# Two-layer tree-routed leaf-FFN attention with a recurrent scan mixer between layers

A Trainium2 kernel in raw Bass, and a series of changes to it. Each change is traced through the code, then its result is given.

The kernel keeps eight batches in the SBUF tensor `X` and runs two groups of four through route, leaves, attention, mixer, then route, leaves, attention again. `route` normalises rows, picks one of 16 leaves for each of three trees and scatters rows to DRAM tensors `xs`; `leaves` runs the two-layer network of each 128-row slot into `ys`; `attention` gathers `q`, `k` and `v` rows back and adds a softmax attention to `X`; `mixer` adds a gated recurrence computed with scans. Python generators fill one instruction list per engine, and a cost-driven loop interleaves the two groups while `held` keeps each part to one group at a time. Order between engines comes only from tokens, a semaphore and a value, that are passed to `Queue.wait` and kept in places such as the `free` lists of slots. The lists are replayed on the engines at the end, and the sync queue then waits for the output DMAs.

## The inputs

The reference program's inputs, by name, type and shape:

~~~text
L0_attn_x: float32 [8, 1024, 128]
L0_attn_W_q: float32 [512, 128]
L0_attn_W_k: float32 [512, 128]
L0_attn_W_v: float32 [128, 128]
L0_attn_W_alpha_w: float32 [512, 128]
L0_attn_W_alpha_b: float32 [512]
L0_attn_W_o: float32 [128, 128]
L0_ffn_q_node_w: float32 [15, 128]
L0_ffn_q_node_b: float32 [15]
L0_ffn_q_w1: float32 [16, 128, 64]
L0_ffn_q_b1: float32 [16, 64]
L0_ffn_q_w2: float32 [16, 64, 128]
L0_ffn_q_b2: float32 [16, 128]
L0_ffn_k_node_w: float32 [15, 128]
L0_ffn_k_node_b: float32 [15]
L0_ffn_k_w1: float32 [16, 128, 64]
L0_ffn_k_b1: float32 [16, 64]
L0_ffn_k_w2: float32 [16, 64, 128]
L0_ffn_k_b2: float32 [16, 128]
L0_ffn_v_node_w: float32 [15, 128]
L0_ffn_v_node_b: float32 [15]
L0_ffn_v_w1: float32 [16, 128, 64]
L0_ffn_v_b1: float32 [16, 64]
L0_ffn_v_w2: float32 [16, 64, 128]
L0_ffn_v_b2: float32 [16, 128]
~~~

## The kernel

This version passes the check below.

~~~python
from contextlib import ExitStack
import concourse.bass as bass
from concourse import mybir
P = 128
D = 128
S = 1024
NB = 8
GB = 4
NG = NB // GB
TB = S // P
NT = GB * TB
NF = 3
NL = 16
FL = NF * NL
HID = 64
NN = NL - 1
SLOTS = -(-(NT + NL - 1) // 4) * 4
QUADS = SLOTS // 4
WCOL = 196
H = 8
DH = 64
HD = H * DH
GH = GB * H
LN_EPS = 1e-5
EPS = 1e-8
ATT_SCALE = 1.0 / float(D) ** 0.5
MIX_SCALE = 1.0 / float(DH) ** 0.5
FAR = -1.0e30
ALU = mybir.AluOpType
ACT = mybir.ActivationFunctionType
F32 = mybir.dt.float32
F32R = mybir.dt.float32r
BF16 = mybir.dt.bfloat16
I32 = mybir.dt.int32
AX_X = mybir.AxisListType.X
C_ID = 0
C_NEGL = C_ID + P
C_RST = C_NEGL + P
C_THR = C_RST + FL * NT
C_RST16 = C_THR + NT
C_SLOT = C_RST16 + FL
C_F16 = C_SLOT + 1
C_SEL = C_F16 + NF
C_END = C_SEL + GH
class Queue:
    def __init__(self, name, sem):
        self.name, self.sem, self.count, self.items, self.seen = name, sem, 0, [], {}
    def wait(self, *tokens):
        for t in tokens:
            if t is None:
                continue
            if isinstance(t, list):
                self.wait(*t)
                continue
            sem, value = t
            if self.seen.get(sem.name, 0) < value:
                self.seen[sem.name] = value
                self.items.append(lambda e, s=sem, v=value: e.wait_ge(s, v))
    def do(self, fn, *waits):
        self.wait(*waits)
        self.count += 1
        self.items.append(lambda e, f=fn, s=self.sem: f(e).then_inc(s, 1))
        return (self.sem, self.count)
    def quiet(self, fn, *waits):
        self.wait(*waits)
        self.items.append(lambda e, f=fn: f(e))
    def dma(self, fn, flow, *waits):
        self.wait(*waits)
        sem, value = flow.step()
        self.items.append(lambda e, f=fn, s=sem: f(e).then_inc(s, 16))
        return (sem, value)
class Flow:
    def __init__(self, sems):
        self.sems, self.n = sems, 0
    def step(self):
        k = self.n
        self.n += 1
        return self.sems[k % len(self.sems)], 16 * (k // len(self.sems) + 1)
class Slot:
    def __init__(self, ap):
        self.ap, self.free = ap, []
class Ring:
    def __init__(self, slots):
        self.slots, self.n = slots, 0
    def take(self):
        s = self.slots[self.n % len(self.slots)]
        self.n += 1
        return s
def build_kernel(nc, io):
    ctx = ExitStack()
    def sb(name, shape, dt):
        return ctx.enter_context(nc.sbuf_tensor(name, shape, dt))
    def sem(name):
        return ctx.enter_context(nc.semaphore(name))
    def flow(name, n):
        return Flow([sem(f"{name}{i}") for i in range(n)])
    PE = Queue("tensor", sem("s_pe"))
    AC = Queue("scalar", sem("s_act"))
    VE = Queue("vector", sem("s_dve"))
    PO = Queue("gpsimd", sem("s_pool"))
    SP = Queue("sync", sem("s_sp"))
    pairs = [ctx.enter_context(nc.psum_tensor(f"pair{i}", [P, 2, 512], F32)) for i in range(2)]
    singles = [ctx.enter_context(nc.psum_tensor(f"one{i}", [P, 512], F32)) for i in range(4)]
    pair_ring = Ring([Slot(t) for t in pairs])
    bank_ring = Ring([Slot(t) for t in singles])
    xs = {(g, f): nc.dram_tensor(f"xs{g}{f}", [SLOTS * P, D], F32, kind="Internal").ap() for g in range(NG) for f in range(NF)}
    ys = {(g, f): nc.dram_tensor(f"ys{g}{f}", [SLOTS * P, D], F32, kind="Internal").ap() for g in range(NG) for f in range(NF)}
    cst = sb("cst", [P, C_END - FL * NT], F32)
    rst = sb("rst", [P, FL * NT], BF16)
    negl = sb("negl", [P, P], BF16)
    ones = sb("ones", [P, P], BF16)
    sel = sb("sel", [2 * GH, GH], F32R)
    nodew = sb("nodew", [P, NF * NN], F32)
    nodeb = sb("nodeb", [P, NF * NN], F32)
    wq_h = sb("wq_h", [P, 3 * HD], F32R)
    wq_l = sb("wq_l", [P, 3 * HD], F32R)
    wv_h = sb("wv_h", [P, D], F32R)
    wv_l = sb("wv_l", [P, D], F32R)
    wo = sb("wo", [P, D], F32)
    ab_h = sb("ab_h", [1, HD], F32R)
    ab_l = sb("ab_l", [1, HD], F32R)
    one_r = sb("one_r", [1, P], F32R)
    def cc(c, n):
        c = c if c < C_RST else c - FL * NT
        return cst[:, c:c + n]
    ident = cc(C_ID, P)
    X = sb("X", [P, NB * TB, D], F32)
    x_tok = [None] * (NB * TB)
    XH = sb("XH", [P, NT, D], F32)
    xh_free = []
    scr = sb("scr", [P, FL * NT], F32)
    oh = sb("oh", [P, FL * NT], BF16)
    cum = sb("cum", [P, FL * NT], BF16)
    pl = sb("pl", [P, NT * NF, 14], BF16)
    stats = sb("stats", [P, TB, 6], F32)
    mv = sb("mv", [P, TB, 2], F32)
    rstd = sb("rstd", [P, 3 * TB], F32)
    sm = sb("sm", [P, 8, FL], F32)
    posf = sb("posf", [P, NT], F32)
    pos = [sb(f"pos{g}", [P, NF, NT], I32) for g in range(NG)]
    leaf = [sb(f"leaf{g}", [SLOTS, NF], I32) for g in range(NG)]
    xq_ring = Ring([Slot(sb(f"xq{i}", [P, 4, D], F32)) for i in range(3)])
    w_ring = Ring([Slot(sb(f"wl{i}", [P, 4, WCOL], F32)) for i in range(3)])
    xt_ring = Ring([Slot(sb(f"xt{i}", [P, 4, P], F32)) for i in range(2)])
    hid_ring = Ring([Slot(sb(f"hid{i}", [HID + 1, 4, P], F32)) for i in range(2)])
    yo_ring = Ring([Slot(sb(f"yo{i}", [P, 4, D], F32)) for i in range(2)])
    raw_ring = Ring([Slot(sb(f"raw{i}", [P, D], F32)) for i in range(6)])
    v_ring = Ring([Slot(sb(f"v{i}", [P, TB, D], F32)) for i in range(2)])
    qk = {(n, p): Slot(sb(f"{n}{p}", [P, S], F32R)) for n in "qk" for p in "hl"}
    pr_ring = Ring([Slot(sb(f"pr{i}", [P, S], F32)) for i in range(1)])
    pt_ring = Ring([Slot(sb(f"pt{i}", [P, 4, P], F32)) for i in range(3)])
    st_ring = Ring([Slot(sb(f"st{i}", [P, 4], F32)) for i in range(4)])
    mt_h = Slot(sb("mt_h", [P, 512], F32R))
    mt_l = Slot(sb("mt_l", [P, 512], F32R))
    xm = Slot(sb("xm", [P, 4, D], F32))
    m_st = sb("m_st", [P, 4, 6], F32)
    m_mv = sb("m_mv", [P, 4, 2], F32)
    m_rs = sb("m_rs", [P, 12], F32)
    pr_b = Slot(sb("pr_b", [P, HD], F32))
    sp_ring = Ring([Slot(sb(f"sp{i}", [P, HD], F32)) for i in range(2)])
    tok_a = Slot(sb("tok_a", [P, TB, GH], F32))
    tok_b = Slot(sb("tok_b", [P, TB, GH], F32))
    vt = Slot(sb("vt", [P, GB, S], F32))
    wu_free = []
    wu = [sb(f"wu{i}", [2 * GH, S], F32R) for i in range(2)]
    uv_ring = Ring([Slot(sb(f"uv{i}", [P, S], F32)) for i in range(2)])
    yh_ring = Ring([Slot(sb(f"yh{i}", [P, S], F32)) for i in range(1)])
    ysum = Slot(sb("ysum", [P, S], F32))
    seq_slots = [uv_ring.slots[0], uv_ring.slots[1], yh_ring.slots[0], ysum]
    sa, sbb, smx, sl = (s.ap[0:GH] for s in seq_slots)
    f_in = flow("f_in", 1)
    f_const = flow("f_const", 1)
    f_zero = flow("f_zero", 1)
    f_out = flow("f_out", 1)
    f_xq = flow("f_xq", 3)
    f_w = [flow(f"f_w{j}_", 3) for j in range(4)]
    f_y = flow("f_y", 2)
    f_sc = {(g, f): flow(f"f_sc{g}{f}", 1) for g in range(NG) for f in range(NF)}
    f_raw = flow("f_raw", 6)
    f_v = flow("f_v", 2)
    def setup():
        xq0 = xq_ring.slots[0].ap
        v0 = v_ring.slots[0].ap.rearrange("p t d -> p (t d)")
        v1 = v_ring.slots[1].ap.rearrange("p t d -> p (t d)")
        for c0, n, dst in ((0, C_RST, 0), (C_THR, C_END - C_THR, C_RST)):
            c = SP.dma(lambda e, c0=c0, n=n, dst=dst: e.dma_start(cst[:, dst:dst + n], io["cst"][:, c0:c0 + n]), f_const)
        c = SP.dma(lambda e: e.dma_start(nodew[:], io["nodew"]), f_const)
        c = SP.dma(lambda e: e.dma_start(nodeb[:], io["nodeb"].partition_broadcast(P)), f_const)
        xv = io["x"].rearrange("b (t p) d -> p (b t) d", p=P)
        for b in range(NB):
            t = SP.dma(lambda e, b=b: e.dma_start(X[:, b * TB:(b + 1) * TB, :], xv[:, b * TB:(b + 1) * TB, :]), in_flows[b])
            for i in range(TB):
                x_tok[b * TB + i] = [t]
            if b == 0:
                c = SP.dma(lambda e: e.dma_start(scr[:], io["cst"][:, C_RST:C_THR]), f_const)
                c = SP.dma(lambda e: e.dma_start(wo[:], io["wo"]), f_const)
                c = SP.dma(lambda e: e.dma_start(xq0[:, 0, :], io["wv"]), f_const)
                c = SP.dma(lambda e: e.dma_start(xq0[0:1, 1:4, :].rearrange("p a b -> p (a b)")[:, 0:384],
                                                 io["alpha_b"][:, 0:384]), f_const)
                c = SP.dma(lambda e: e.dma_start(xq_ring.slots[1].ap[0:1, 0, :], io["alpha_b"][:, 384:512]), f_const)
                c = SP.dma(lambda e: e.dma_start(v0, io["wqka"][:, 0:1024]), f_const)
                c = SP.dma(lambda e: e.dma_start(v1[:, 0:512], io["wqka"][:, 1024:1536]), f_const)
        t0 = VE.do(lambda e: e.memset(uv_ring.slots[0].ap[:], 0.0))
        for r in hid_ring.slots:
            r.free = [PO.do(lambda e, r=r: e.memset(r.ap[HID:HID + 1], 1.0))]
        VE.do(lambda e: e.memset(ones[:], 1.0))
        zsrc = uv_ring.slots[0].ap
        for gf in xs:
            zv = xs[gf].rearrange("(n p r) d -> n p (r d)", p=P, r=8)
            for n in range(SLOTS // 8):
                z = AC.dma(lambda e, n=n, zv=zv: e.dma_start(zv[n], zsrc[:]), f_zero, t0)
        uv_ring.slots[0].free = [z]
        V = VE.do
        V(lambda e: e.tensor_copy(negl[:], cc(C_NEGL, P)), c)
        V(lambda e: e.tensor_copy(rst[:], scr[:]))
        V(lambda e: e.tensor_copy(sel[:], cst[0:2 * GH, C_SEL - FL * NT:C_SEL - FL * NT + GH]))
        V(lambda e: e.memset(one_r[:].bitcast(F32), 1.0))
        last = None
        for hi, lo, src in ((wv_h[:], wv_l[:], xq0[:, 0, :]),
                            (ab_h[:, 0:384], ab_l[:, 0:384], xq0[0:1, 1:4, :].rearrange("p a b -> p (a b)")),
                            (ab_h[:, 384:512], ab_l[:, 384:512], xq_ring.slots[1].ap[0:1, 0, :]),
                            (wq_h[:, 0:1024], wq_l[:, 0:1024], v0),
                            (wq_h[:, 1024:1536], wq_l[:, 1024:1536], v1[:, 0:512])):
            a = V(lambda e, hi=hi, src=src: e.tensor_copy(hi, src))
            last = V(lambda e, hi=hi, lo=lo, src=src: e.tensor_tensor(lo, src, hi.bitcast(F32), ALU.subtract), a)
        for s in xq_ring.slots + v_ring.slots:
            s.free = [last]
        return z, c, last
    in_flows = [flow(f"f_in{b}_", 1) for b in range(NB)]
    zeroed, _, ready = setup()
    out_dram = io["out"].rearrange("b (t p) d -> p (b t) d", p=P)
    def norm(tiles, dst, st_t, mv_t, rs_t, free, src_tok):
        n = len(tiles)
        for j, i in enumerate(tiles):
            a = VE.do(lambda e, j=j, i=i: e.bn_stats(st_t[:, j, :], X[:, i, :]), *src_tok[i])
        for j in range(n):
            a = VE.do(lambda e, j=j: e.bn_aggr(mv_t[:, j, :], st_t[:, j, :]), a)
        r0, ve, w = rs_t[:, 0:n], rs_t[:, n:2 * n], rs_t[:, 2 * n:3 * n]
        a = VE.do(lambda e: e.tensor_scalar(ve, mv_t[:, 0:n, 1], LN_EPS, None, ALU.add), a)
        a = AC.do(lambda e: e.activation(r0, ve, ACT.Ln), a)
        a = AC.do(lambda e: e.activation(r0, r0, ACT.Exp, scale=-0.5), a)
        a = VE.do(lambda e: e.tensor_tensor(w, r0, r0, ALU.mult), a)
        a = VE.do(lambda e: e.tensor_tensor(w, w, ve, ALU.mult), a)
        a = VE.do(lambda e: e.tensor_scalar(w, w, -0.5, 1.5, ALU.mult, ALU.add), a)
        a = VE.do(lambda e: e.tensor_tensor(r0, r0, w, ALU.mult), a)
        VE.wait(*free)
        for j, i in enumerate(tiles):
            t = VE.do(lambda e, j=j, i=i: e.tensor_scalar(dst[j], X[:, i, :], mv_t[:, j, 0:1], rs_t[:, j:j + 1],
                                                          ALU.subtract, ALU.mult), a)
        return t
    sc_done = {}
    def route(g):
        for hb in range(GB):
            tiles = [g * NT + hb * TB + j for j in range(TB)]
            dst = [XH[:, hb * TB + j, :] for j in range(TB)]
            t = norm(tiles, dst, stats, mv, rstd, xh_free, x_tok)
            if hb == GB - 1:
                del xh_free[:]
            score = bank_ring.take()
            for q in range(2):
                bank = bank_ring.take()
                if bank is score:
                    raise ValueError("bank in use")
                for j in range(4):
                    i = hb * TB + q * 4 + j
                    a = PE.do(lambda e, j=j, i=i, bank=bank: e.transpose(bank.ap[:, j * P:(j + 1) * P], XH[:, i, :], ident),
                              t, bank.free, ready)
                xt = xt_ring.take()
                a = AC.do(lambda e, xt=xt, bank=bank: e.copy(xt.ap[:].rearrange("p a b -> p (a b)"), bank.ap[:]), a, xt.free)
                bank.free = [a]
                for j in range(4):
                    k = q * 4 + j
                    s = PE.do(lambda e, j=j, k=k, xt=xt, score=score: e.matmul(score.ap[:, k * 45:k * 45 + 45], xt.ap[:, j, :], nodew[:],
                                                                  start=True, stop=True), a, score.free)
                xt.free = [s]
            nbc = nodeb[:].unsqueeze(1).to_broadcast([P, TB, NF * NN])
            dst = scr[:, hb * TB * 45:(hb + 1) * TB * 45].rearrange("p (t n) -> p t n", n=45)
            s = VE.do(lambda e, dst=dst, score=score, nbc=nbc: e.tensor_tensor(
                dst, score.ap[:, 0:360].rearrange("p (t n) -> p t n", n=45), nbc, ALU.add), s)
            score.free = [s]
            yield 6.0
        n45 = NT * 45
        a = VE.do(lambda e: e.tensor_scalar(scr[:, 0:n45], scr[:, 0:n45], 0.0, None, ALU.is_ge), s)
        bits = scr[:, 0:n45].rearrange("p (m n) -> p m n", n=NN)
        V = VE.do
        a1 = V(lambda e: e.tensor_copy(pl[:, :, 1], bits[:, :, 0]), a)
        a = V(lambda e: e.tensor_scalar(pl[:, :, 0], bits[:, :, 0], -1.0, 1.0, ALU.mult, ALU.add), a)
        prev = pl[:, :, 0:2]
        off = 2
        for lev in (1, 2):
            n = 2 ** lev
            cur = pl[:, :, off:off + 2 * n].rearrange("p m (i two) -> p m i two", two=2)
            a = V(lambda e, cur=cur, prev=prev, n=n: e.tensor_tensor(cur[:, :, :, 1], prev, bits[:, :, n - 1:2 * n - 1],
                                                                     ALU.mult), a, a1)
            a = V(lambda e, cur=cur, prev=prev: e.tensor_tensor(cur[:, :, :, 0], prev, cur[:, :, :, 1], ALU.subtract), a)
            prev = pl[:, :, off:off + 2 * n]
            off += 2 * n
        ohv = oh[:].rearrange("p (f l two i) -> p f l two i", f=NF, two=2, i=NT)
        p4 = prev.rearrange("p (i f) l -> p f l i", f=NF)
        b4 = bits[:, :, 7:15].rearrange("p (i f) l -> p f l i", f=NF)
        for f in range(NF):
            a1 = V(lambda e, f=f: e.tensor_tensor(ohv[:, f, :, 1, :], p4[:, f], b4[:, f], ALU.mult), a)
            a2 = V(lambda e, f=f: e.tensor_tensor(ohv[:, f, :, 0, :], p4[:, f], ohv[:, f, :, 1, :], ALU.subtract), a1)
        a = V(lambda e: e.tensor_tensor_scan(cum[:], rst[:], oh[:], 0.0, ALU.mult, ALU.add), a2)
        tot = bank_ring.take()
        c3 = cum[:].rearrange("p (c i) -> p c i", i=NT)
        t = PE.do(lambda e: e.matmul(tot.ap[:, 0:FL], ones[:], c3[:, :, NT - 1], start=True, stop=True), a, tot.free)
        m, ci, base, nn = sm[:, 0, :], sm[:, 1, :], sm[:, 2, :], sm[:, 3, :]
        t = V(lambda e: e.tensor_copy(nn, tot.ap[:, 0:FL]), t)
        tot.free = [t]
        big = scr[:].rearrange("p (c i) -> p c i", i=NT)
        thr = cc(C_THR, NT).unsqueeze(1).to_broadcast([P, FL, NT])
        t = V(lambda e: e.tensor_tensor(big, nn.unsqueeze(2).to_broadcast([P, FL, NT]), thr, ALU.is_gt), t, a)
        t = V(lambda e: e.reduce_sum(m, big, AX_X), t)
        t = V(lambda e: e.tensor_tensor_scan(ci, cc(C_RST16, FL), m, 0.0, ALU.mult, ALU.add), t)
        t = V(lambda e: e.tensor_tensor(base, ci, m, ALU.subtract), t)
        t = V(lambda e: e.tensor_scalar(base, base, float(P), None, ALU.mult), t)
        c16 = sm[0:SLOTS, 4, :]
        l3 = sm[0:SLOTS, 5, 0:NF]
        u = V(lambda e: e.tensor_scalar(c16, ci[0:SLOTS], cc(C_SLOT, 1)[0:SLOTS], None, ALU.is_le), t)
        u = V(lambda e: e.reduce_sum(l3, c16.rearrange("p (f l) -> p f l", f=NF), AX_X), u)
        u = V(lambda e: e.scalar_tensor_tensor(l3, l3, float(NL - 1), cc(C_F16, NF)[0:SLOTS], ALU.min, ALU.add), u)
        u = V(lambda e: e.tensor_copy(leaf[g][:], l3), u)
        yield 8.0
        for f in FORDER:
            bank = bank_ring.take()
            sl_ = slice(f * NL * NT, (f + 1) * NL * NT)
            PE.do(lambda e, bank=bank, sl_=sl_: e.matmul(bank.ap[:], negl[:], oh[:, sl_], start=True, stop=False), a, bank.free)
            r = PE.do(lambda e, bank=bank, sl_=sl_: e.matmul(bank.ap[:], ones[:], cum[:, sl_], start=False, stop=True))
            w = scr[:, sl_].rearrange("p (l i) -> p l i", i=NT)
            bb = base[:, f * NL:(f + 1) * NL].unsqueeze(2).to_broadcast([P, NL, NT])
            r = V(lambda e, bank=bank, w=w, bb=bb: e.tensor_tensor(w, bank.ap[:].rearrange("p (l i) -> p l i", i=NT), bb,
                                                                   ALU.add), r, t)
            bank.free = [r]
            r = V(lambda e, w=w, sl_=sl_: e.tensor_tensor(w, w, oh[:, sl_].rearrange("p (l i) -> p l i", i=NT), ALU.mult), r)
            r = V(lambda e, w=w: e.reduce_sum(posf[:], w.rearrange("p l i -> p i l"), AX_X), r)
            r = V(lambda e, f=f: e.tensor_copy(pos[g][:, f, :], posf[:]), r)
            for i in range(NT):
                tk = PO.dma(lambda e, f=f, i=i: e.indirect_dma_start(
                    xs[g, f], bass.IndirectOffsetOnAxis(ap=pos[g][:, f, i:i + 1], axis=0), XH[:, i, :], None),
                    f_sc[g, f], r, zeroed)
            sc_done[g, f] = tk
            xh_free.append(tk)
            yield 3.0
        leaf_tok[g] = u
    leaf_tok = {}
    FORDER = (1, 0, 2)
    y_done = {}
    y_last = [None]
    def leaves(g):
        todo = [(f, u) for f in FORDER for u in range(QUADS)]
        n = len(todo)
        st = {}
        def load(k):
            f, u = todo[k]
            c0 = u * 4 * P
            x = xq_ring.take()
            w = w_ring.take()
            tx = SP.dma(lambda e, x=x: e.dma_start(x.ap[:], xs[g, f][c0:c0 + 4 * P].rearrange("(t p) d -> p t d", p=P)),
                        f_xq, x.free, sc_done[g, f])
            tw = []
            for j in range(4):
                def go(e, j=j, w=w):
                    r = e.value_load(leaf[g][u * 4 + j:u * 4 + j + 1, f:f + 1], min_val=0, max_val=FL - 1)
                    return e.dma_start(w.ap[:, j, :], io["wp"][bass.ds(r, 1)].rearrange("o p c -> p (o c)"))
                tw.append(SP.dma(go, f_w[j], w.free, leaf_tok[g]))
            st[k] = (x, tx, w, tw)
        def turn(k):
            x, tx, w, tw = st[k]
            bank = bank_ring.take()
            for j in range(4):
                a = PE.do(lambda e, j=j: e.transpose(bank.ap[:, j * P:(j + 1) * P], x.ap[:, j, :], ident), tx, bank.free)
            x.free = [a]
            xt = xt_ring.take()
            fn = lambda e: e.tensor_copy(xt.ap[:].rearrange("p a b -> p (a b)"), bank.ap[:])
            fa = lambda e: e.copy(xt.ap[:].rearrange("p a b -> p (a b)"), bank.ap[:])
            a = AC.do(fa, a, xt.free) if k % 2 else VE.do(fn, a, xt.free)
            bank.free = [a]
            st[k] = (xt, a, w, tw)
        def first(k):
            xt, tx, w, tw = st[k]
            bank = bank_ring.take()
            for j in range(4):
                a = PE.do(lambda e, j=j: e.matmul(bank.ap[0:HID, j * P:(j + 1) * P], w.ap[:, j, 0:HID], xt.ap[:, j, :],
                                                  start=True, stop=True), tx, tw[j], bank.free)
            xt.free = [a]
            hid = hid_ring.take()
            for j in range(4):
                b1 = w.ap[0:HID, j, HID + D:HID + D + 1]
                if k % 2:
                    b = VE.do(lambda e, j=j, b1=b1: e.tensor_scalar(hid.ap[0:HID, j, :], bank.ap[0:HID, j * P:(j + 1) * P],
                                                                    b1, 0.0, ALU.add, ALU.max), a, hid.free)
                else:
                    b = AC.do(lambda e, j=j, b1=b1: e.activation(hid.ap[0:HID, j, :], bank.ap[0:HID, j * P:(j + 1) * P],
                                                                 ACT.Relu, bias=b1), a, hid.free)
            bank.free = [b]
            st[k] = (hid, b, w, tw)
        def second(k):
            hid, th, w, tw = st.pop(k)
            f, u = todo[k]
            bank = bank_ring.take()
            for j in range(4):
                a = PE.do(lambda e, j=j: e.matmul(bank.ap[:, j * D:(j + 1) * D], hid.ap[:, j, :],
                                                  w.ap[0:HID + 1, j, HID:HID + D], start=True, stop=True), th, bank.free)
            hid.free = [a]
            w.free = [a]
            yo = yo_ring.take()
            fn = lambda e: e.tensor_copy(yo.ap[:].rearrange("p a b -> p (a b)"), bank.ap[:])
            fa = lambda e: e.copy(yo.ap[:].rearrange("p a b -> p (a b)"), bank.ap[:])
            a = AC.do(fa, a, yo.free) if k % 2 else VE.do(fn, a, yo.free)
            bank.free = [a]
            c0 = u * 4 * P
            t = SP.dma(lambda e: e.dma_start(ys[g, f][c0:c0 + 4 * P].rearrange("(t p) d -> p t d", p=P), yo.ap[:]),
                       f_y, a, y_read.get((g, f)))
            yo.free = [t]
            y_done[g, f] = [y_last[0], t]
            y_last[0] = t
        load(0)
        for k in range(n + 2):
            if 0 <= k - 2:
                second(k - 2)
            if k + 1 < n and k + 1 >= 1:
                load(k + 1)
            if 0 <= k - 1 < n:
                first(k - 1)
            if k < n:
                turn(k)
            yield 2.3
    y_read = {}
    def attention(g, last_layer):
        for b in range(GB):
            gathered = {}
            for name, f in (("k", 1), ("q", 0)):
                hi, lo = qk[name, "h"], qk[name, "l"]
                for q in range(2):
                    bank = bank_ring.take()
                    for j in range(4):
                        raw = raw_ring.take()
                        i = b * TB + q * 4 + j
                        t = PO.dma(lambda e, raw=raw, i=i, f=f: e.indirect_dma_start(
                            raw.ap[:], None, ys[g, f], bass.IndirectOffsetOnAxis(ap=pos[g][:, f, i:i + 1], axis=0)),
                            f_raw, raw.free, y_done[g, f])
                        a = PE.do(lambda e, raw=raw, j=j, bank=bank: e.transpose(bank.ap[:, j * P:(j + 1) * P], raw.ap[:], ident),
                                  t, bank.free)
                        raw.free = [a]
                    y_read[g, f] = t
                    c = slice(q * 512, (q + 1) * 512)
                    a = AC.do(lambda e, bank=bank, c=c, hi=hi: e.copy(hi.ap[:, c], bank.ap[:]), a, hi.free)
                    a2 = VE.do(lambda e, bank=bank, c=c, hi=hi, lo=lo: e.tensor_tensor(
                        lo.ap[:, c], bank.ap[:], hi.ap[:, c].bitcast(F32), ALU.subtract), a, lo.free)
                    bank.free = [a2]
                    gathered[name] = a2
                    if q == 0 and b < 0:
                        yield 1.0
            v = v_ring.take()
            for i in range(TB):
                tv = PO.dma(lambda e, v=v, i=i, b=b: e.indirect_dma_start(
                    v.ap[:, i, :], None, ys[g, 2], bass.IndirectOffsetOnAxis(ap=pos[g][:, 2, b * TB + i:b * TB + i + 1], axis=0)),
                    f_v, v.free, y_done[g, 2])
            y_read[g, 2] = tv
            ready_qk = [gathered["k"], gathered["q"]]
            state = {}
            def scores(i, half):
                if half == 0:
                    state[i] = pair_ring.take()
                s = state[i]
                r = slice(i * P, (i + 1) * P)
                c = slice(half * 512, (half + 1) * 512)
                PE.do(lambda e: e.matmul(s.ap[:, half, :], qk["q", "h"].ap[:, r], qk["k", "h"].ap[:, c], start=True, stop=False),
                      *ready_qk, s.free)
                PE.do(lambda e: e.matmul(s.ap[:, half, :], qk["q", "h"].ap[:, r], qk["k", "l"].ap[:, c], start=False, stop=False))
                a = PE.do(lambda e: e.matmul(s.ap[:, half, :], qk["q", "l"].ap[:, r], qk["k", "h"].ap[:, c], start=False,
                                             stop=True))
                for sl_ in qk.values():
                    sl_.free = [a]
                if half == 1:
                    st = st_ring.take()
                    m = VE.do(lambda e: e.reduce_max(st.ap[:, 0:1], s.ap[:].rearrange("p a b -> p (a b)"), AX_X), a, st.free)
                    m = VE.do(lambda e: e.tensor_scalar(st.ap[:, 1:2], st.ap[:, 0:1], -ATT_SCALE, None, ALU.mult), m)
                    state[i] = (s, st, m)
            def expo(i):
                s, st, m = state[i]
                pr = pr_ring.take()
                x = AC.do(lambda e: e.activation(pr.ap[:], s.ap[:].rearrange("p a b -> p (a b)"), ACT.Exp, bias=st.ap[:, 1:2],
                                                 scale=ATT_SCALE, accum_out=st.ap[:, 2:3]), m, pr.free)
                s.free = [x]
                state[i] = (pr, st, x)
            def turn(i, half):
                pr, st, x = state[i]
                bank = bank_ring.take()
                for j in range(4):
                    c = half * 4 + j
                    a = PE.do(lambda e, j=j, c=c: e.transpose(bank.ap[:, j * P:(j + 1) * P], pr.ap[:, c * P:(c + 1) * P], ident),
                              x, bank.free)
                pr.free = [a]
                pt = pt_ring.take()
                a = VE.do(lambda e: e.tensor_copy(pt.ap[:].rearrange("p a b -> p (a b)"), bank.ap[:]), a, pt.free) if half else \
                    AC.do(lambda e: e.copy(pt.ap[:].rearrange("p a b -> p (a b)"), bank.ap[:]), a, pt.free)
                bank.free = [a]
                return pt, a
            def values(i, half, pt, a, o):
                for j in range(4):
                    c = half * 4 + j
                    r = PE.do(lambda e, j=j, c=c, v=v: e.matmul(o.ap[:, 0:D], pt.ap[:, j, :], v.ap[:, c, :], start=(c == 0),
                                                           stop=(c == TB - 1)), a, o.free, v_tok)
                pt.free = [r]
                return r
            def close(i, o, r):
                pr, st, x = state.pop(i)
                t = VE.do(lambda e: e.tensor_scalar(st.ap[:, 3:4], st.ap[:, 2:3], 2.0, None, ALU.mult), x)
                t = VE.do(lambda e: e.reciprocal(st.ap[:, 3:4], st.ap[:, 3:4]), t)
                xi = g * NT + b * TB + i
                t = VE.do(lambda e: e.scalar_tensor_tensor(X[:, xi, :], o.ap[:, 0:D], st.ap[:, 3:4], X[:, xi, :],
                                                           ALU.mult, ALU.add), t, r)
                o.free = [t]
                st.free = [t]
                x_tok[xi] = [t]
                return t
            v_tok = [tv, (f_v.sems[(f_v.n - 2) % 2], 16 * ((f_v.n - 2) // 2 + 1))]
            yield 4.0
            scores(0, 0)
            scores(0, 1)
            expo(0)
            yield 1.5
            for i in range(TB):
                pt0, a0 = turn(i, 0)
                if i + 1 < TB:
                    scores(i + 1, 0)
                pt1, a1 = turn(i, 1)
                o = bank_ring.take()
                r = values(i, 0, pt0, a0, o)
                if i + 1 < TB:
                    scores(i + 1, 1)
                    expo(i + 1)
                r = values(i, 1, pt1, a1, o)
                t = close(i, o, r)
                v.free = [r]
                yield 4.0
            if last_layer:
                c = slice((g * GB + b) * TB, (g * GB + b + 1) * TB)
                done.append(SP.dma(lambda e, c=c: e.dma_start(out_dram[:, c, :], X[:, c, :]), f_out, t))
    done = []
    def mixer(g):
        for b in range(GB):
            for hb in range(2):
                t0 = g * NT + b * TB + hb * 4
                t = norm([t0 + j for j in range(4)], [xm.ap[:, j, :] for j in range(4)], m_st, m_mv, m_rs, xm.free, x_tok)
                bank = bank_ring.take()
                for j in range(4):
                    a = PE.do(lambda e, j=j, bank=bank: e.transpose(bank.ap[:, j * P:(j + 1) * P], xm.ap[:, j, :], ident),
                              t, bank.free)
                xm.free = [a]
                a = AC.do(lambda e, bank=bank: e.copy(mt_h.ap[:], bank.ap[:]), a, mt_h.free)
                tl = VE.do(lambda e, bank=bank: e.tensor_tensor(mt_l.ap[:], bank.ap[:], mt_h.ap[:].bitcast(F32), ALU.subtract),
                           a, mt_l.free)
                bank.free = [tl]
                bank = bank_ring.take()
                PE.do(lambda e, bank=bank: e.matmul(bank.ap[:], wv_h[:], mt_h.ap[:], start=True, stop=False), tl, bank.free)
                PE.do(lambda e, bank=bank: e.matmul(bank.ap[:], wv_h[:], mt_l.ap[:], start=False, stop=False))
                a = PE.do(lambda e, bank=bank: e.matmul(bank.ap[:], wv_l[:], mt_h.ap[:], start=False, stop=True))
                vd = vt.ap[:, b, hb * 512:(hb + 1) * 512]
                a = VE.do(lambda e, bank=bank, vd=vd: e.tensor_scalar(vd, bank.ap[:], 0.0, 2.0 * EPS, ALU.is_ge, ALU.mult),
                          a, vt.free)
                a = VE.do(lambda e, bank=bank, vd=vd: e.scalar_tensor_tensor(vd, vd, -EPS, bank.ap[:], ALU.add, ALU.add), a)
                bank.free = [a]
                v_made = a
                yield 4.0
                for j in range(4):
                    r = slice(j * P, (j + 1) * P)
                    i = hb * 4 + j
                    col = slice(b * H, (b + 1) * H)
                    bk = []
                    for n in range(3):
                        bank = bank_ring.take()
                        bk.append(bank)
                        w = slice(n * HD, (n + 1) * HD)
                        PE.do(lambda e, r=r, w=w, bank=bank: e.matmul(bank.ap[:], mt_h.ap[:, r], wq_h[:, w], start=True,
                                                                      stop=False), tl, bank.free)
                        PE.do(lambda e, r=r, w=w, bank=bank: e.matmul(bank.ap[:], mt_h.ap[:, r], wq_l[:, w], start=False,
                                                                      stop=False))
                        a = PE.do(lambda e, r=r, w=w, bank=bank, n=n: e.matmul(bank.ap[:], mt_l.ap[:, r], wq_h[:, w],
                                                                               start=False, stop=(n < 2)))
                        if n == 2:
                            PE.do(lambda e, bank=bank: e.matmul(bank.ap[:], one_r[:], ab_h[:], start=False, stop=False))
                            al = PE.do(lambda e, bank=bank: e.matmul(bank.ap[:], one_r[:], ab_l[:], start=False, stop=True))
                        if n == 0:
                            q0 = sp_ring.take()
                            q1 = AC.do(lambda e, bank=bank, q0=q0: e.mul(q0.ap[:], bank.ap[:], MIX_SCALE), a, q0.free)
                            bank.free = [q1]
                        if n == 1:
                            p = VE.do(lambda e, bk=bk, q0=q0: e.tensor_tensor(
                                pr_b.ap[:], q0.ap[:], bk[1].ap[:], ALU.mult), a, q1, pr_b.free)
                            bk[1].free = [p]
                            q0.free = [p]
                            p = VE.do(lambda e, i=i, col=col: e.reduce_sum(
                                tok_b.ap[:, i, col], pr_b.ap[:].rearrange("p (h d) -> p h d", h=H), AX_X), p, tok_b.free)
                            pr_b.free = [p]
                    s = sp_ring.take()
                    x = AC.do(lambda e, s=s, bk=bk: e.activation(s.ap[:], bk[2].ap[:], ACT.Abs), al, s.free)
                    x = AC.do(lambda e, s=s: e.activation(s.ap[:], s.ap[:], ACT.Exp, scale=-1.0), x)
                    x = AC.do(lambda e, s=s: e.activation(s.ap[:], s.ap[:], ACT.Ln, bias=1.0), x)
                    x = VE.do(lambda e, s=s, bk=bk: e.scalar_tensor_tensor(s.ap[:], bk[2].ap[:], 0.0, s.ap[:], ALU.max, ALU.add),
                              x)
                    bk[2].free = [x]
                    x = VE.do(lambda e, s=s, i=i, col=col: e.reduce_sum(
                        tok_a.ap[:, i, col], s.ap[:].rearrange("p (h d) -> p h d", h=H), AX_X), x, tok_a.free)
                    s.free = [x]
                    yield 2.8
                mt_h.free = [al]
                mt_l.free = [al]
        for src, dst, sc in ((tok_a, sa, -1.0), (tok_b, sbb, 1.0)):
            for q in range(2):
                bank = bank_ring.take()
                for j in range(4):
                    a = PE.do(lambda e, j=j, q=q, src=src, bank=bank: e.transpose(bank.ap[0:GH, j * P:(j + 1) * P],
                                                                                  src.ap[:, q * 4 + j, :], ident),
                              x, bank.free)
                e_ = VE.do(lambda e, q=q, dst=dst, bank=bank, sc=sc: e.tensor_scalar(
                    dst[:, q * 512:(q + 1) * 512], bank.ap[0:GH, :], sc, None, ALU.mult), a, [s.free for s in seq_slots])
                bank.free = [e_]
            src.free = [a]
        V = VE.do
        yield 3.0
        a = V(lambda e: e.tensor_tensor_scan(smx[:], sa[:], sbb[:], FAR, ALU.add, ALU.max), e_)
        a = V(lambda e: e.tensor_tensor(sa[:, 1:S], sa[:, 1:S], smx[:, 0:S - 1], ALU.add), a)
        a = V(lambda e: e.tensor_tensor(sa[:, 1:S], sa[:, 1:S], smx[:, 1:S], ALU.subtract), a)
        a = V(lambda e: e.memset(sa[:, 0:1], FAR), a)
        b_ = V(lambda e: e.tensor_tensor(sbb[:], sbb[:], smx[:], ALU.subtract), a)
        a = AC.do(lambda e: e.activation(sa[:], sa[:], ACT.Exp), a)
        b_ = AC.do(lambda e: e.activation(sbb[:], sbb[:], ACT.Exp), b_)
        yield 8.0
        a = V(lambda e: e.tensor_tensor_scan(sl[:], sa[:], sbb[:], 0.0, ALU.mult, ALU.add), a, b_)
        r_ = V(lambda e: e.reciprocal(smx[:], sl[:]), a)
        a = V(lambda e: e.tensor_tensor(sa[:, 1:S], sa[:, 1:S], sl[:, 0:S - 1], ALU.mult), a)
        a = V(lambda e: e.tensor_tensor(sa[:], sa[:], smx[:], ALU.mult), a, r_)
        b_ = V(lambda e: e.tensor_tensor(sbb[:], sbb[:], smx[:], ALU.mult), b_, r_)
        VE.wait(*wu_free)
        for w, src in ((wu[0], sa), (wu[1], sbb)):
            h_ = V(lambda e, w=w, src=src: e.tensor_copy(w[0:GH, :], src[:]), a, b_)
            l_ = V(lambda e, w=w, src=src: e.tensor_tensor(w[GH:2 * GH, :], src[:], w[0:GH, :].bitcast(F32), ALU.subtract), h_)
        for s_ in seq_slots:
            s_.free = [l_]
        yield 9.0
        for b in range(GB):
            for h in range(H):
                c = sel[:, b * H + h:b * H + h + 1].to_broadcast([2 * GH, P])
                pu = pair_ring.take()
                pw = pair_ring.take()
                for pp, w in ((pu, wu[1]), (pw, wu[0])):
                    for q in range(2):
                        a = PE.do(lambda e, pp=pp, q=q, c=c, w=w: e.matmul(pp.ap[:, q, :], c, w[:, q * 512:(q + 1) * 512],
                                                                           start=True, stop=True), l_, pp.free)
                    if pp is pu:
                        au = a
                uv = uv_ring.take()
                m = V(lambda e, uv=uv, pu=pu, b=b: e.tensor_tensor(uv.ap[:], pu.ap[:].rearrange("p a b -> p (a b)"),
                                                                  vt.ap[:, b, :], ALU.mult), au, v_made, uv.free)
                pu.free = [m]
                yh = ysum if h == 0 else yh_ring.take()
                n_ = V(lambda e, uv=uv, yh=yh, pw=pw: e.tensor_tensor_scan(
                    yh.ap[:], pw.ap[:].rearrange("p a b -> p (a b)"), uv.ap[:], 0.0, ALU.mult, ALU.add), a, m, yh.free)
                pw.free = [n_]
                uv.free = [n_]
                if h:
                    n_ = V(lambda e, yh=yh: e.tensor_tensor(ysum.ap[:], ysum.ap[:], yh.ap[:], ALU.add), n_)
                    yh.free = [n_]
                yield 3.3
            for q in range(2):
                bank = bank_ring.take()
                for j in range(4):
                    a = PE.do(lambda e, j=j, q=q, bank=bank: e.matmul(
                        bank.ap[:, j * D:(j + 1) * D], ysum.ap[:, (q * 4 + j) * P:(q * 4 + j + 1) * P], wo[:], start=True,
                        stop=True), n_, bank.free)
                t0 = g * NT + b * TB + q * 4
                xv = X[:, t0:t0 + 4, :].rearrange("p a b -> p (a b)")
                t = V(lambda e, xv=xv, bank=bank: e.tensor_tensor(xv, xv, bank.ap[:], ALU.add), a)
                bank.free = [t]
                for j in range(4):
                    x_tok[t0 + j] = [t]
            ysum.free = [a]
        vt.free = [n_]
        wu_free[:] = [a]
    def stream(g):
        for layer in range(2):
            for name, part in (("route", route(g)), ("leaves", leaves(g)), ("attention", attention(g, layer == 1)),
                               ("mixer", mixer(g) if layer == 0 else ())):
                while name in held:
                    yield None
                held.add(name)
                yield from part
                held.discard(name)
    held = set()
    run = [[0.0, stream(0)], [OFFSET, stream(1)]]
    while run:
        run.sort(key=lambda r: r[0])
        r = run[0]
        try:
            cost = next(r[1])
            r[0] = r[0] + cost if cost is not None else run[1][0] + 0.01
        except StopIteration:
            run.remove(r)
    SP.wait(done[-1])
    block = ctx.enter_context(nc.Block())
    for q in (SP, AC, VE, PO, PE):
        def program(e, q=q):
            if q is AC:
                e.preload_act_table_set("natural_log_exp_and_others")
            for item in q.items:
                item(e)
        {"sync": block.sync, "scalar": block.scalar, "vector": block.vector, "gpsimd": block.gpsimd,
         "tensor": block.tensor}[q.name](program)
    ctx.close()
OFFSET = 150.0
def constants():
    import numpy as np
    c = np.zeros((P, C_END), np.float32)
    c[:, C_ID:C_ID + P] = np.eye(P)
    c[:, C_NEGL:C_NEGL + P] = -np.tril(np.ones((P, P)))
    rst = np.ones((FL, NT))
    rst[:, 0] = 0
    c[:, C_RST:C_THR] = rst.reshape(-1)
    c[:, C_THR:C_THR + NT] = np.arange(NT) * P
    r16 = np.ones((NF, NL))
    r16[:, 0] = 0
    c[:, C_RST16:C_RST16 + FL] = r16.reshape(-1)
    c[:, C_SLOT] = np.arange(P)
    c[:, C_F16:C_F16 + NF] = np.arange(NF) * NL
    c[0:GH, C_SEL:C_SEL + GH] = np.eye(GH)
    c[GH:2 * GH, C_SEL:C_SEL + GH] = np.eye(GH)
    return c
def kernel(**inputs):
    import numpy as np
    import concourse.bacc as bacc
    from concourse.bass_utils import run_bass_kernel_spmd
    a = {k[3:]: np.asarray(v) for k, v in inputs.items()}
    fs = "qkv"
    wp = np.zeros((FL, P, WCOL), np.float32)
    for n, f in enumerate(fs):
        s = slice(n * NL, (n + 1) * NL)
        wp[s, :, 0:HID] = a[f"ffn_{f}_w1"]
        wp[s, 0:HID, HID:HID + D] = a[f"ffn_{f}_w2"]
        wp[s, HID, HID:HID + D] = a[f"ffn_{f}_b2"]
        wp[s, 0:HID, HID + D] = a[f"ffn_{f}_b1"]
    arrays = {
        "x": a["attn_x"],
        "cst": constants(),
        "nodew": np.ascontiguousarray(np.concatenate([a[f"ffn_{f}_node_w"] for f in fs], 0).T),
        "nodeb": np.concatenate([a[f"ffn_{f}_node_b"] for f in fs], 0),
        "wp": wp,
        "wqka": np.ascontiguousarray(np.concatenate([a["attn_W_q"], a["attn_W_k"], a["attn_W_alpha_w"]], 0).T),
        "wv": np.ascontiguousarray(a["attn_W_v"].T),
        "wo": np.ascontiguousarray(a["attn_W_o"].T),
        "alpha_b": a["attn_W_alpha_b"].reshape(1, HD),
    }
    nc = bacc.Bacc("TRN2", target_bir_lowering=False, num_devices=1)
    io = {}
    for k, v in arrays.items():
        io[k] = nc.dram_tensor(f"in_{k}", v.shape, mybir.dt.from_np(v.dtype), kind="ExternalInput").ap()
    io["out"] = nc.dram_tensor("out_x", (NB, S, D), F32, kind="ExternalOutput").ap()
    build_kernel(nc, io)
    r = run_bass_kernel_spmd(nc, [{f"in_{k}": v for k, v in arrays.items()}], core_ids=[0])
    return r.results[0]["out_x"]
~~~

## The check

Each version is built for the chip and then run in the instruction-level simulator with its race detector on. The run must end, and the outputs must be finite and agree with the reference within bounds. A version can fail by a data race (a PSUM bank conflict among them), a semaphore race, a deadlock, NaN or inf, wrong values, a read of memory that it has not written, or a refusal by the build. The simulator fills memory that was never written with NaN and refuses most reads of bytes that still belong to an earlier tile.

## Change 1, to the kernel above

~~~diff
--- before.py
+++ after.py
@@ -454,7 +454,7 @@
                         yield 1.0
             v = v_ring.take()
             for i in range(TB):
-                tv = PO.dma(lambda e, v=v, i=i, b=b: e.indirect_dma_start(
+                tv = PO.dma(lambda e, v=v, i=i: e.indirect_dma_start(
                     v.ap[:, i, :], None, ys[g, 2], bass.IndirectOffsetOnAxis(ap=pos[g][:, 2, b * TB + i:b * TB + i + 1], axis=0)),
                     f_v, v.free, y_done[g, 2])
             y_read[g, 2] = tv
@@ -678,12 +678,14 @@
                 for j in range(4):
                     x_tok[t0 + j] = [t]
             ysum.free = [a]
+            if UPTO == 1:
+                done.append(SP.dma(lambda e, b=b: e.dma_start(out_dram[:, (g*GB+b)*TB:(g*GB+b+1)*TB, :], X[:, (g*GB+b)*TB:(g*GB+b+1)*TB, :]), f_out, t))
         vt.free = [n_]
         wu_free[:] = [a]
     def stream(g):
-        for layer in range(2):
-            for name, part in (("route", route(g)), ("leaves", leaves(g)), ("attention", attention(g, layer == 1)),
-                               ("mixer", mixer(g) if layer == 0 else ())):
+        for layer in range(1 + (UPTO == 2)):
+            for name, part in (("route", route(g)), ("leaves", leaves(g)), ("attention", attention(g, layer == 1 or UPTO == 0)),
+                               ("mixer", mixer(g) if layer == 0 and UPTO > 0 else ())):
                 while name in held:
                     yield None
                 held.add(name)
@@ -711,6 +713,7 @@
          "tensor": block.tensor}[q.name](program)
     ctx.close()
 OFFSET = 150.0
+UPTO = 2
 def constants():
     import numpy as np
     c = np.zeros((P, C_END), np.float32)
~~~

The change adds a module-level `UPTO`, set to 2, that selects layers, parts and an extra output DMA, and drops the `b=b` default from the lambda of the `v` gather. Two things are to be checked: whether `b` in that lambda still names its own batch when the queue items are run, and whether `stream` with `UPTO = 2` yields the same parts as before.

The gather's index is `pos[g][:, 2, b * TB + i:b * TB + i + 1]`, inside a lambda that binds `v` and `i` as defaults. `Queue.dma` only appends that lambda; `program` calls it through `item(e)`, after the `while run:` loop has exhausted both streams. By then `for b in range(GB)` of that `attention` generator has ended, and its `b` is 3. All 32 gathers of one `attention` therefore take columns 24 to 31 of `pos[g][:, 2]`, the rows of the group's fourth batch.

They still wait on `y_done[g, 2]`, so the data is finite and ordered. The `k` and `q` gathers bind `i=i`, computed when queued, so batches 0, 1 and 2 of each group weight another batch's rows in `values`, and `close` adds the result to `X`.

With `UPTO = 2`, `range(1 + (UPTO == 2))` gives two layers, `layer == 1 or UPTO == 0` holds only for layer 1, and one mixer remains. `stream` yields the same parts, but six of eight output batches hold wrong numbers.

Verdict: it gives wrong values.

Result: the version gave wrong values.

~~~text
output 0 (8, 1024, 128): relative error 6.298e-01 (under 2e-2 is asked for); farthest at (1, 117, 87): 0.9600753784179688 for -5.073028564453125
~~~

## Change 2, to the kernel above

~~~diff
--- before.py
+++ after.py
@@ -38,7 +38,8 @@
 C_RST = C_NEGL + P
 C_THR = C_RST + FL * NT
 C_RST16 = C_THR + NT
-C_SLOT = C_RST16 + FL
+C_FOFF = C_RST16 + FL
+C_SLOT = C_FOFF + FL
 C_F16 = C_SLOT + 1
 C_SEL = C_F16 + NF
 C_END = C_SEL + GH
@@ -103,8 +104,8 @@
     singles = [ctx.enter_context(nc.psum_tensor(f"one{i}", [P, 512], F32)) for i in range(4)]
     pair_ring = Ring([Slot(t) for t in pairs])
     bank_ring = Ring([Slot(t) for t in singles])
-    xs = {(g, f): nc.dram_tensor(f"xs{g}{f}", [SLOTS * P, D], F32, kind="Internal").ap() for g in range(NG) for f in range(NF)}
-    ys = {(g, f): nc.dram_tensor(f"ys{g}{f}", [SLOTS * P, D], F32, kind="Internal").ap() for g in range(NG) for f in range(NF)}
+    xs = [nc.dram_tensor(f"xs{g}", [NF * SLOTS * P, D], F32, kind="Internal").ap() for g in range(NG)]
+    ys = [nc.dram_tensor(f"ys{g}", [NF * SLOTS * P, D], F32, kind="Internal").ap() for g in range(NG)]
     cst = sb("cst", [P, C_END - FL * NT], F32)
     rst = sb("rst", [P, FL * NT], BF16)
     negl = sb("negl", [P, P], BF16)
@@ -144,7 +145,7 @@
     xt_ring = Ring([Slot(sb(f"xt{i}", [P, 4, P], F32)) for i in range(2)])
     hid_ring = Ring([Slot(sb(f"hid{i}", [HID + 1, 4, P], F32)) for i in range(2)])
     yo_ring = Ring([Slot(sb(f"yo{i}", [P, 4, D], F32)) for i in range(2)])
-    raw_ring = Ring([Slot(sb(f"raw{i}", [P, D], F32)) for i in range(6)])
+    raw_ring = Ring([Slot(sb(f"raw{i}", [P, D], F32)) for i in range(8)])
     v_ring = Ring([Slot(sb(f"v{i}", [P, TB, D], F32)) for i in range(2)])
     qk = {(n, p): Slot(sb(f"{n}{p}", [P, S], F32R)) for n in "qk" for p in "hl"}
     pr_ring = Ring([Slot(sb(f"pr{i}", [P, S], F32)) for i in range(1)])
@@ -174,9 +175,9 @@
     f_out = flow("f_out", 1)
     f_xq = flow("f_xq", 3)
     f_w = [flow(f"f_w{j}_", 3) for j in range(4)]
-    f_y = flow("f_y", 2)
+    f_y = {(g, f): flow(f"f_y{g}{f}", 1) for g in range(NG) for f in range(NF)}
     f_sc = {(g, f): flow(f"f_sc{g}{f}", 1) for g in range(NG) for f in range(NF)}
-    f_raw = flow("f_raw", 6)
+    f_raw = flow("f_raw", 8)
     f_v = flow("f_v", 2)
     def setup():
         xq0 = xq_ring.slots[0].ap
@@ -205,9 +206,9 @@
             r.free = [PO.do(lambda e, r=r: e.memset(r.ap[HID:HID + 1], 1.0))]
         VE.do(lambda e: e.memset(ones[:], 1.0))
         zsrc = uv_ring.slots[0].ap
-        for gf in xs:
-            zv = xs[gf].rearrange("(n p r) d -> n p (r d)", p=P, r=8)
-            for n in range(SLOTS // 8):
+        for g in range(NG):
+            zv = xs[g].rearrange("(n p r) d -> n p (r d)", p=P, r=8)
+            for n in range(NF * SLOTS // 8):
                 z = AC.dma(lambda e, n=n, zv=zv: e.dma_start(zv[n], zsrc[:]), f_zero, t0)
         uv_ring.slots[0].free = [z]
         V = VE.do
@@ -314,7 +315,7 @@
         t = V(lambda e: e.reduce_sum(m, big, AX_X), t)
         t = V(lambda e: e.tensor_tensor_scan(ci, cc(C_RST16, FL), m, 0.0, ALU.mult, ALU.add), t)
         t = V(lambda e: e.tensor_tensor(base, ci, m, ALU.subtract), t)
-        t = V(lambda e: e.tensor_scalar(base, base, float(P), None, ALU.mult), t)
+        t = V(lambda e: e.scalar_tensor_tensor(base, base, 128.0, cc(C_FOFF, FL), ALU.mult, ALU.add), t)
         c16 = sm[0:SLOTS, 4, :]
         l3 = sm[0:SLOTS, 5, 0:NF]
         u = V(lambda e: e.tensor_scalar(c16, ci[0:SLOTS], cc(C_SLOT, 1)[0:SLOTS], None, ALU.is_le), t)
@@ -337,7 +338,7 @@
             r = V(lambda e, f=f: e.tensor_copy(pos[g][:, f, :], posf[:]), r)
             for i in range(NT):
                 tk = PO.dma(lambda e, f=f, i=i: e.indirect_dma_start(
-                    xs[g, f], bass.IndirectOffsetOnAxis(ap=pos[g][:, f, i:i + 1], axis=0), XH[:, i, :], None),
+                    xs[g], bass.IndirectOffsetOnAxis(ap=pos[g][:, f, i:i + 1], axis=0), XH[:, i, :], None),
                     f_sc[g, f], r, zeroed)
             sc_done[g, f] = tk
             xh_free.append(tk)
@@ -409,12 +410,11 @@
             fa = lambda e: e.copy(yo.ap[:].rearrange("p a b -> p (a b)"), bank.ap[:])
             a = AC.do(fa, a, yo.free) if k % 2 else VE.do(fn, a, yo.free)
             bank.free = [a]
-            c0 = u * 4 * P
-            t = SP.dma(lambda e: e.dma_start(ys[g, f][c0:c0 + 4 * P].rearrange("(t p) d -> p t d", p=P), yo.ap[:]),
-                       f_y, a, y_read.get((g, f)))
+            c0 = (f * SLOTS + u * 4) * P
+            t = SP.dma(lambda e: e.dma_start(ys[g][c0:c0 + 4 * P].rearrange("(t p) d -> p t d", p=P), yo.ap[:]),
+                       f_y[g, f], a, y_read.get((g, f)))
             yo.free = [t]
-            y_done[g, f] = [y_last[0], t]
-            y_last[0] = t
+            y_done[g, f] = t
         load(0)
         for k in range(n + 2):
             if 0 <= k - 2:
@@ -438,7 +438,7 @@
                         raw = raw_ring.take()
                         i = b * TB + q * 4 + j
                         t = PO.dma(lambda e, raw=raw, i=i, f=f: e.indirect_dma_start(
-                            raw.ap[:], None, ys[g, f], bass.IndirectOffsetOnAxis(ap=pos[g][:, f, i:i + 1], axis=0)),
+                            raw.ap[:], None, ys[g], bass.IndirectOffsetOnAxis(ap=pos[g][:, f, i:i + 1], axis=0)),
                             f_raw, raw.free, y_done[g, f])
                         a = PE.do(lambda e, raw=raw, j=j, bank=bank: e.transpose(bank.ap[:, j * P:(j + 1) * P], raw.ap[:], ident),
                                   t, bank.free)
@@ -454,8 +454,8 @@
                         yield 1.0
             v = v_ring.take()
             for i in range(TB):
-                tv = PO.dma(lambda e, v=v, i=i, b=b: e.indirect_dma_start(
-                    v.ap[:, i, :], None, ys[g, 2], bass.IndirectOffsetOnAxis(ap=pos[g][:, 2, b * TB + i:b * TB + i + 1], axis=0)),
+                tv = PO.dma(lambda e, v=v, i=i: e.indirect_dma_start(
+                    v.ap[:, i, :], None, ys[g], bass.IndirectOffsetOnAxis(ap=pos[g][:, 2, b * TB + i:b * TB + i + 1], axis=0)),
                     f_v, v.free, y_done[g, 2])
             y_read[g, 2] = tv
             ready_qk = [gathered["k"], gathered["q"]]
@@ -699,7 +699,7 @@
             r[0] = r[0] + cost if cost is not None else run[1][0] + 0.01
         except StopIteration:
             run.remove(r)
-    SP.wait(done[-1])
+    SP.wait(*done)
     block = ctx.enter_context(nc.Block())
     for q in (SP, AC, VE, PO, PE):
         def program(e, q=q):
@@ -723,6 +723,7 @@
     r16 = np.ones((NF, NL))
     r16[:, 0] = 0
     c[:, C_RST16:C_RST16 + FL] = r16.reshape(-1)
+    c[:, C_FOFF:C_FOFF + FL] = np.repeat(np.arange(NF), NL) * SLOTS * P
     c[:, C_SLOT] = np.arange(P)
     c[:, C_F16:C_F16 + NF] = np.arange(NF) * NL
     c[0:GH, C_SEL:C_SEL + GH] = np.eye(GH)
~~~

The change merges the per-`f` tensors `xs` and `ys` into one per group with row offsets from `C_FOFF`, and reworks `f_y`, `raw_ring`, the `v` gather and the final wait. Two things are to be checked: whether every access to `xs` and `ys`, `load` included, fits the new lists and offsets, and whether the `v` gather's lambda reads its own batch's `b` when run.

`xs` and `ys` are now lists with one tensor per group. The scatter and gathers index `xs[g]` and `ys[g]`, and `base` gains 6144 rows per `f` from `C_FOFF`. `load` still says `xs[g, f][c0:c0 + 4 * P]`, a tuple index on a list. The `v` gather's lambda no longer binds `b`, so it reads 3 when called. `SP.wait(*done)` adds waits on partial counts of one semaphore. All three faults act after every tensor is allocated, so none is reached.

The `sb` calls come first. The Trainium skill, on its SBUF page, gives 224 KiB per partition less 16 KiB of DMA-descriptor scratch: about 208 KiB. In the starting kernel the tensors before `ysum` sum to 208096 bytes, with `X` at 32768, `XH` and `vt` at 16384 each and the four `qk` tiles at 16384 together.

`cst` grows by `FL` columns, 192 bytes, and two more `raw` tiles add 1024, giving 209312. That leaves about 3,500 bytes before any rounding. `ysum` needs `S` times 4, which is 4096, so its allocation fails and the kernel is not built.

Verdict: the build refuses it.

Result: the version was refused by the build.

~~~text
AssertionError: ran out of SBUF while allocating tensor ysum (dt.float32[128, 1024]); need 4096B, have 3360B (base=225984, top=229344)
  line 761, in kernel: build_kernel(nc, io)
  line 169, in build_kernel: ysum = Slot(sb("ysum", [P, S], F32))
  line 93, in sb: return ctx.enter_context(nc.sbuf_tensor(name, shape, dt))
~~~

## Change 3, to the kernel above

~~~diff
--- before.py
+++ after.py
@@ -699,7 +699,7 @@
             r[0] = r[0] + cost if cost is not None else run[1][0] + 0.01
         except StopIteration:
             run.remove(r)
-    SP.wait(done[-1])
+    SP.wait(*done)
     block = ctx.enter_context(nc.Block())
     for q in (SP, AC, VE, PO, PE):
         def program(e, q=q):
~~~

The change makes the sync queue wait at the end for every token in `done` instead of the last one only. Two things are to be checked: whether waits on the intermediate values of the single `f_out` semaphore are sound while later output DMAs may be in flight, and whether the final wait still covers all writes to `out_dram`.

`f_out` holds one semaphore, and `Flow.step` gives the eight output DMAs the values 16, 32 and so on to 128. Each is queued with one wait, on `t`, the vector token of the batch's last `close`; its own wait never names `f_out`. The Trainium skill, on its DMA page, states that a DMA's increments come from up to 16 engines that finish independently, and that completion is not FIFO per issuing engine.

`SP.wait(*done)` stands behind all eight DMAs on the sync queue. Take the fifth token, 80. The last four output DMAs can be in flight together, so 80 is reached by the first four plus the fifth, or equally by the first four plus the eighth. The wait does not identify the DMA whose token it carries, which is a semaphore race.

The last token asks for 8 times 16, or 128, which needs every DMA landed, so `out_dram` stays covered. The earlier waits guard only the next wait, so a chip would not be harmed; the race detector's rule is what breaks.

Verdict: it fails with a semaphore race.

Result: the version failed with a semaphore race.

~~~text
SemaphoreRace: SP (I-8756) waits for semaphore $108 f_out0 >= 80, which can be met by SP (I-8743) (incremented it to 80) and also by SP (I-8749) (incremented it to 128): on hardware the wait may pass after either.
~~~

## Change 4, to the kernel above

~~~diff
--- before.py
+++ after.py
@@ -144,7 +144,7 @@
     xt_ring = Ring([Slot(sb(f"xt{i}", [P, 4, P], F32)) for i in range(2)])
     hid_ring = Ring([Slot(sb(f"hid{i}", [HID + 1, 4, P], F32)) for i in range(2)])
     yo_ring = Ring([Slot(sb(f"yo{i}", [P, 4, D], F32)) for i in range(2)])
-    raw_ring = Ring([Slot(sb(f"raw{i}", [P, D], F32)) for i in range(6)])
+    raw_ring = Ring([Slot(sb(f"raw{i}", [P, D], F32)) for i in range(8)])
     v_ring = Ring([Slot(sb(f"v{i}", [P, TB, D], F32)) for i in range(2)])
     qk = {(n, p): Slot(sb(f"{n}{p}", [P, S], F32R)) for n in "qk" for p in "hl"}
     pr_ring = Ring([Slot(sb(f"pr{i}", [P, S], F32)) for i in range(1)])
@@ -174,9 +174,9 @@
     f_out = flow("f_out", 1)
     f_xq = flow("f_xq", 3)
     f_w = [flow(f"f_w{j}_", 3) for j in range(4)]
-    f_y = flow("f_y", 2)
+    f_y = {(g, f): flow(f"f_y{g}{f}", 1) for g in range(NG) for f in range(NF)}
     f_sc = {(g, f): flow(f"f_sc{g}{f}", 1) for g in range(NG) for f in range(NF)}
-    f_raw = flow("f_raw", 6)
+    f_raw = flow("f_raw", 8)
     f_v = flow("f_v", 2)
     def setup():
         xq0 = xq_ring.slots[0].ap
~~~

The change raises `raw_ring` and `f_raw` from six to eight entries and turns `f_y` from one flow into a dictionary of flows keyed by `(g, f)`. Two things are to be checked: whether the two added `raw` tiles fit in SBUF beside the other allocations, and whether what `second` passes as `f_y` is an object whose `step` `Queue.dma` can call.

Each `raw` tile is `[P, D]` in `F32`, 512 bytes per partition, so eight take 4096 where six took 3072. The Trainium skill, on its SBUF page, gives 224 KiB per partition less 16 KiB of DMA-descriptor scratch, which is about 208 KiB. With six `raw` tiles the tensors allocated before `ysum` sum to 208096: `X` takes 32768, `XH` and `vt` 16384 each, the four `qk` tiles 16384 together, `wq_h` with `wq_l` 12288, and the rest the remainder.

With eight the sum is 209120, which leaves about 3,700 bytes before any rounding. `ysum`, from `sb("ysum", [P, S], F32)`, is the last `sb` call and needs 1024 times 4, or 4096 bytes. It does not fit.

`f_y` is now a dictionary, and `second` hands `f_y` itself to `SP.dma`, where `Queue.dma` calls `flow.step()`; a dictionary has no `step`. That is a second fault, but `second` runs only when the `while run:` loop drives `stream`, after all `sb` calls. The allocation is met first, and the build refuses the kernel.

Verdict: the build refuses it.

Result: the version was refused by the build.

~~~text
AssertionError: ran out of SBUF while allocating tensor ysum (dt.float32[128, 1024]); need 4096B, have 3552B (base=225792, top=229344)
  line 760, in kernel: build_kernel(nc, io)
  line 168, in build_kernel: ysum = Slot(sb("ysum", [P, S], F32))
  line 92, in sb: return ctx.enter_context(nc.sbuf_tensor(name, shape, dt))
~~~
